# A change to a kernel

A Trainium2 kernel in raw Bass for eight cores. Each change is traced through the code before it is run; then its result is given, and at the end why.

## The inputs

The reference program's inputs, by name, type and shape, before any split over the cores:

~~~text
L0_attn_x: float32 [4, 4096, 1024]
L0_attn_wq: float32 [1024, 1024]
L0_attn_wk: float32 [256, 1024]
L0_attn_wv: float32 [256, 1024]
L0_attn_wo: float32 [1024, 1024]
L0_attn_q_norm_w: float32 [64]
L0_attn_k_norm_w: float32 [64]
L0_ffn_W_r: float32 [1024, 1024]
L0_ffn_W_k: float32 [1024, 1024]
L0_ffn_W_v: float32 [1024, 1024]
L0_ffn_mu_r: float32 [1024]
L0_ffn_mu_k: float32 [1024]
~~~

## The kernel

This version passes the check below. Parts that the changes do not touch are left out, as marked.

~~~python
import numpy as np
import concourse.bass as bass
import concourse.mybir as mybir
from concourse.bass_utils import run_bass_kernel_spmd
F32 = mybir.dt.float32
AF = mybir.ActivationFunctionType
ALU = mybir.AluOpType
AX = mybir.AxisListType
D = 1024
NCH = 8
NH = 16
B, L = 4, 4096
CORE_T = 2048
HALO = 16
TILE = 512
NT = CORE_T // TILE
KW = TILE + HALO
VW = TILE + 32
QB = 32
KB = 48
NPAIR = TILE // (2 * QB)
NEG = -1e30
NB = 11
SEG = 7
SLOTS = NB * SEG
NRING = 10
J_KV, J_Q, J_K, J_R, J_V, J_O = 0, 1, 3, 5, 7, 9
FIRST = {"xn": 0, "xk": 21, "xr": 35, "ka": 49, "o": 63}
TIDX = {"xn": 0, "xk": 1, "xr": 2, "ka": 3, "o": 4}
SEG_RAW = {0: 0, 2: 1, 5: 3}
SEG_S = {1: 2, 3: 3, 4: 1, 6: 4}
S_SEG = {1: 4, 2: 1, 3: 3, 4: 6}
def _mask(first):
    sl = np.array([2.0 ** (-0.5 * (h + 1)) for h in range(NH)], dtype=np.float64)
    m = np.full((4, QB, 2, 2, 2, KB), NEG, dtype=np.float64)
    for g in range(4):
        for par in range(2):
            for b in range(2):
                for i in range(QB):
                    for sub in range(2):
                        for j in range(i, i + 17):
                            if first and sub == 0 and j < 16:
                                continue
                            m[g, i, par, b, sub, j] = sl[4 * g + 2 * b + par] * (j - i - 16)
    return m.astype(np.float32).reshape(128, 8 * KB)
def _consts():
    c = {}
    c["ident"] = np.eye(128, dtype=np.float32)
    sel = np.zeros((128, 3 * 32), dtype=np.float32)
    selT = np.zeros((128, 3 * 128), dtype=np.float32)
    blk = np.zeros((128, 128), dtype=np.float32)
    for p in range(128):
        par = p // 64
        for a in range(3):
            sel[p, 32 * a + 2 * a + par] = 1.0 / 64.0
            for g in range(4):
                selT[32 * g + 2 * a + par, 128 * a + p] = 1.0 if a == 2 else 0.125
        blk[p, 64 * par: 64 * par + 64] = 1.0 / 64.0
    c["sel"], c["selT"], c["blk"] = sel, selT, blk
    return c
def build_program():
    nc = bass.Bass("TRN2", target_bir_lowering=False)
    inp = lambda name, shape: nc.dram_tensor(name, shape, F32, kind="ExternalInput").ap()
    xin = inp("xin", [D, HALO + CORE_T])
    yout = nc.dram_tensor("yout", [D, CORE_T], F32, kind="ExternalOutput").ap()
    w_raw = inp("w_raw", [NB * 4 * 128, 1024])
    w_sum = nc.dram_tensor("w_sum", [NB * 4 * 128, 1024], F32, kind="Internal").ap()
    c_ident = inp("c_ident", [128, 128])
    c_mask0 = inp("c_mask0", [128, 8 * KB])
    c_mask = inp("c_mask", [128, 8 * KB])
    c_sel = inp("c_sel", [128, 96])
    c_selT = inp("c_selT", [128, 384])
    c_blk = inp("c_blk", [128, 128])
    c_qnw = inp("c_qnw", [128, 1])
    c_knw = inp("c_knw", [128, 1])
    c_mur = inp("c_mur", [128, NCH])
    c_muk = inp("c_muk", [128, NCH])
    c_scal = inp("c_scal", [128, 2])
    sb = lambda name, shape: nc.alloc_sbuf_tensor(name, shape, F32).ap()
    pm = lambda name, shape: nc.alloc_psum_tensor(name, shape, F32).ap()
    xbuf = sb("xbuf", [128, NCH * TILE])
    xnbuf = sb("xnbuf", [128, NCH * (TILE + 1)])
    xrbuf = sb("xrbuf", [128, NCH * TILE])
    xkbuf = sb("xkbuf", [128, NCH * TILE])
# ... lines 85 to 97 left out
    pbuf = [sb("p0", [128, 512]), sb("p1", [128, 512])]
    ptbuf = sb("ptbuf", [128, 512])
    nmx = sb("nmx", [128, 8])
    psum_l = sb("psum_l", [128, 16])
    ident = sb("ident", [128, 128])
    sel = sb("sel", [128, 96])
    selT = sb("selT", [128, 384])
    blk = sb("blk", [128, 128])
    onesd = sb("onesd", [128, 128])
    qnw = sb("qnw", [128, 1])
    knw = sb("knw", [128, 1])
    mur = sb("mur", [128, NCH])
    muk = sb("muk", [128, NCH])
    scal = sb("scal", [128, 2])
    xhbuf = sb("xhbuf", [128, NCH * HALO])
    xhsq = sb("xhsq", [128, NCH * HALO])
    htmp = sb("htmp", [128, HALO])
    khsq = sb("khsq", [128, 2 * HALO])
    psA = pm("psA", [128, 512])
    psB = pm("psB", [128, 512])
    psC = pm("psC", [128, 512])
    psX = pm("psX", [128, 1024])
    psY = pm("psY", [128, 512])
    psZ = pm("psZ", [128, 1024])
    EPS_LN = scal[:, 0:1]
    EPS_RM = scal[:, 1:2]
    chunks = lambda b, w: b.rearrange("p (c t) -> p c t", t=w)
    X3 = chunks(xbuf, TILE)
    XNB = chunks(xnbuf, TILE + 1)
    XN = XNB[:, :, 1:TILE + 1]
    XP = XNB[:, :, 0:TILE]
    KA = XN
    XR3 = chunks(xrbuf, TILE)
    XK3 = chunks(xkbuf, TILE)
    Q3 = chunks(qbuf, TILE)
    R3 = chunks(rbuf, TILE)
# ... lines 134 to 138 left out
    XH3 = chunks(xhbuf, HALO)
    XHSQ3 = chunks(xhsq, HALO)
    KHSQ3 = chunks(khsq, HALO)
    xin3 = xin.rearrange("(c p) t -> p c t", p=128)
    yout3 = yout.rearrange("(c p) t -> p c t", p=128)
    SRC = {"xn": XN, "xk": XK3, "xr": XR3, "ka": KA, "o": Q3}
    BCAST = [psX[:, 0:512], psX[:, 512:1024], psY[:, 0:512], psZ[:, 512:1024]]
    stat = pbuf[0][:, 0:512]
    rows = pbuf[0][:, 0:512]
    def source(j):
        return "xn" if j < J_K else "xk" if j < J_R else "xr" if j < J_V else "ka" if j < J_O else "o"
    def out_view(j, m, n):
        if j == J_KV:
            return (K3, VT3)[m][:, :, HALO + 256 * n: HALO + 256 * n + 256]
        buf = Q3 if j < J_K else KA if j < J_R else R3
        c = 4 * m + 2 * ((j - 1) % 2)
        return buf[:, c:c + 2, 256 * n: 256 * n + 256]
# ... lines 156 to 161 left out
    def c11_scalar(t, j):
        return 7 * t + min(j + 1, 7)
    sem = lambda name: nc.semaphore(name).__enter__()
    with nc.Block() as block:
        d_const, d_mask, d_xh, d_y = sem("d_const"), sem("d_mask"), sem("d_xh"), sem("d_y")
        d_x0 = [sem("d_x0_%d" % i) for i in range(4)]
        d_x, d_xres = [sem("d_x0"), sem("d_x1")], [sem("d_xres0"), sem("d_xres1")]
        d_aux = sem("d_aux")
        d_w = [sem("d_w%d" % i) for i in range(NRING)]
        d_st = [sem("d_st%d" % i) for i in range(NRING)]
        t_seg, t_stat, t_halo, t_kvh, t_khms = sem("t_seg"), sem("t_stat"), sem("t_halo"), sem("t_kvh"), sem("t_khms")
        t_vtr, t_krms, t_qrms, t_rb = sem("t_vtr"), sem("t_krms"), sem("t_qrms"), sem("t_rb")
        t_qk, t_tr, t_pv = sem("t_qk"), sem("t_tr"), sem("t_pv")
        v_init, v_sum, v_fold, v_var, v_rstd, v_xm, v_xn = (sem("v_init"), sem("v_sum"), sem("v_fold"), sem("v_var"),
                                                           sem("v_rstd"), sem("v_xm"), sem("v_xn"))
        v_hvar, v_xh, v_kh = sem("v_hvar"), sem("v_xh"), sem("v_kh")
        v_xk, v_xr = sem("v_xk"), sem("v_xr")
        v_t = [sem("v_t%d" % (i + 1)) for i in range(4)]
        v_u2, v_c22a, v_c22, v_c21, v_c12, v_c11 = (sem("v_u2"), sem("v_c22a"), sem("v_c22"), sem("v_c21"),
                                                    sem("v_c12"), sem("v_c11"))
        v_hcopy, v_rrows, v_app = sem("v_hcopy"), sem("v_rrows"), sem("v_app")
# ... lines 183 to 187 left out
        s_v, s_ksq, s_qsq, s_rrows = sem("s_v"), sem("s_ksq"), sem("s_qsq"), sem("s_rrows")
        s_exp, s_pt, s_o = sem("s_exp"), sem("s_pt"), sem("s_o")
        g_stage, g_x = sem("g_stage"), sem("g_x")
        def sync_program(SY):
            for i in range(4):
                SY.dma_start(out=X3[:, 2 * i:2 * i + 2, :],
                             in_=xin3[:, 2 * i:2 * i + 2, HALO:HALO + TILE]).then_inc(d_x0[i], 16)
            def load(o):
                t, j, s = o // SLOTS, (o % SLOTS) // SEG, o % SEG
                if is_sum0(o):
                    return
                p = o - NRING
                if p >= 0:
                    SY.wait_ge(t_seg, p + 1)
                    if p < SLOTS:
                        if p % SEG == 0:
                            SY.wait_ge(v_sum, 4 * (p // SEG) + 3)
                        elif p % SEG in (1, 2):
                            SY.wait_ge(v_sum, 4 * (p // SEG) + 4)
                        if is_sum0(p):
                            SY.wait_ge(d_st[p % NRING], st_count(p))
                if s in SEG_RAW:
                    src = raw_dram(j, SEG_RAW[s])
                else:
                    src = sum_dram(j, SEG_S[s])
                    first = SEG * j + s
                    SY.wait_ge(d_st[first % NRING], st_count(first))
                SY.dma_start(out=opnd(o), in_=src).then_inc(d_w[o % NRING], 16)
            def load_aux(j):
                if j > 0:
                    SY.wait_ge(v_sum, 4 * (j - 1) + 3)
                    SY.wait_ge(t_kvh, 2)
                SY.dma_start(out=aux[:, :], in_=raw_dram(j, 2)).then_inc(d_aux, 16)
            def store_sum(j, i):
                o = SEG * j + S_SEG[i]
                SY.wait_ge(v_sum, 4 * j + i)
                SY.dma_start(out=sum_dram(j, i), in_=opnd(o)).then_inc(d_st[o % NRING], 16)
            def store_y(t, j):
                c = 2 * (j - J_O)
                SY.wait_ge(g_stage, 3 * (4 * t + j - J_V + 1))
                for m in range(2):
                    SY.dma_start(out=yout3[:, 4 * m + c:4 * m + c + 2, TILE * t:TILE * (t + 1)],
                                 in_=R3[:, 4 * m + c:4 * m + c + 2, :]).then_inc(d_y, 16)
            load(0)
            load(2)
            load_aux(0)
            load(5)
            SY.dma_start(out=mask0[:, :], in_=c_mask0[:, :]).then_inc(d_mask, 16)
            SY.dma_start(out=mask[:, :], in_=c_mask[:, :]).then_inc(d_mask, 16)
            load(7)
            for t in range(NT):
                for k in range(SLOTS):
# ... lines 240 to 250 left out
                            if b + 1 < NB:
                                load_aux(b + 1)
                        if s == 2:
                            store_sum(b, 4)
                    if 9 + g < SLOTS * NT and 9 + g != 7:
                        load(9 + g)
                    if k == 2 and t > 0:
                        store_y(t - 1, J_O + 1)
                    if k == 4 and t + 1 < NT:
                        SY.wait_ge(v_xn, 2 * t + 3)
                        for half in range(2):
                            SY.dma_start(out=X3[:, 4 * half:4 * half + 4, :],
                                         in_=xin3[:, 4 * half:4 * half + 4,
                                                  HALO + TILE * (t + 1):HALO + TILE * (t + 2)]).then_inc(d_x[half], 16)
                    if k == 49:
                        SY.wait_ge(t_seg, SLOTS * t + 49)
                        for c in (0, 4, 2, 6):
                            SY.dma_start(out=XR3[:, c:c + 2, :],
# ... lines 269 to 272 left out
            store_y(NT - 1, J_O + 1)
            SY.wait_ge(d_y, 16 * 4 * NT)
        def tensor_program(T):
            def ln_stat(t):
                T.wait_ge(v_fold, 2 * t + 1)
                T.matmul(psX[:, 0:512], onesd[:, :], XK3[:, 4, :], start=True, stop=True)
                T.wait_ge(v_fold, 2 * t + 2)
                T.matmul(psX[:, 512:1024], onesd[:, :], XK3[:, 0, :], start=True, stop=True).then_inc(t_stat, 1)
            def segment(t, k):
                j, s = k // SEG, k % SEG
# ... lines 283 to 290 left out
                if s == 0:
                    bank, mov = A3, src[:, 0:4, 0:256]
                    if name == "xn" and j == J_KV:
                        T.wait_ge(v_xn, 2 * t + 3 if t else 1)
                    elif j == J_K:
                        T.wait_ge(v_xk, 8 * t + 8)
# ... lines 297 to 300 left out
                    elif j == J_O:
                        T.wait_ge(s_o, NPAIR * t + NPAIR)
                    if bi > 0:
                        if 1 <= j <= J_V:
# ... lines 305 to 337 left out
                mm.then_inc(t_seg, 1)
            def qk(t, p):
                if p == 0:
                    T.wait_ge(v_app, 10 * t + 10)
                else:
                    T.wait_ge(v_sub, NPAIR * t + p)
                for sub in range(2):
                    qo = 2 * QB * p + QB * sub
                    for b in range(2):
                        for g in range(4):
                            for par in range(2):
                                col = 512 * par + 128 * b + 64 * sub
                                mm = T.matmul(psX[32 * g:32 * g + 32, col:col + KB],
                                              Q3[64 * par:64 * par + 64, 2 * g + b, qo:qo + QB],
                                              K3[64 * par:64 * par + 64, b, qo:qo + KB], start=True, stop=True,
                                              tile_position=(64 * par, 32 * g))
                mm.then_inc(t_qk, 1)
            def transposes(t, p):
                T.wait_ge(v_norm, NPAIR * t + p + 1)
                T.wait_ge(s_pt, NPAIR * t + p)
                for kv in range(4):
                    tr = T.transpose(psY[:, 128 * kv:128 * kv + 128], pbuf[p % 2][:, 128 * kv:128 * kv + 128],
                                     ident[:, :])
                tr.then_inc(t_tr, 1)
            def pv(t, p):
                T.wait_ge(s_pt, NPAIR * t + p + 1)
                T.wait_ge(s_o, NPAIR * t + p)
                for b in range(2):
                    for sub in range(2):
                        for par in range(2):
                            out = psZ[64 * par:64 * par + 64, 512 * sub:512 * sub + 256].rearrange(
                                "p (g b q) -> p g b q", g=4, b=2)[:, :, b, :]
                            vc = 256 * p + 128 * b + 64 * par
                            mm = T.matmul(out, vbuf[64 * sub:64 * sub + KB, vc:vc + 64],
                                          ptbuf[64 * sub:64 * sub + KB, 256 * par + 128 * b:256 * par + 128 * b + 128],
                                          start=True, stop=True, tile_position=(64 * sub, 64 * par))
                mm.then_inc(t_pv, 1)
            def rms_rows(ci, a, group, first, last):
                return T.matmul(psZ[32 * group:32 * group + 32, 0:512], sel[:, 32 * a:32 * a + 32], R3[:, ci, :],
                                start=first, stop=last, tile_position=(0, 32 * group), skip_group_check=True)
            def rms_bcast(group, a, out):
                return T.matmul(out, selT[32 * group:32 * group + 32, 128 * a:128 * a + 128],
                                rows[32 * group:32 * group + 32, :], start=True, stop=True,
                                tile_position=(32 * group, 0))
            def kv_halo(m):
                for co in range(2):
                    for ci in range(NCH):
                        w = (opnd(0) if ci < 4 else opnd(2)) if m == 0 else (aux if ci < 4 else opnd(5))
                        cc = 256 * (ci % 4) + 128 * co
                        mm = T.matmul(psZ[:, HALO * (2 * m + co):HALO * (2 * m + co) + HALO], w[:, cc:cc + 128],
                                      XH3[:, ci, :], start=(ci == 0), stop=(ci == NCH - 1))
                mm.then_inc(t_kvh, 1)
# ... lines 390 to 396 left out
            mm.then_inc(t_halo, 1)
            ln_stat(0)
            T.wait_ge(v_xh, 1)
            T.wait_ge(d_w[0], w_count(0))
            T.wait_ge(d_w[2], w_count(2))
            kv_halo(0)
            T.wait_ge(d_const, 16 * 9)
            for t in range(NT):
                for k in range(SLOTS):
                    if t == 0 and k == 1:
                        T.wait_ge(d_aux, 16)
                        T.wait_ge(d_w[5], w_count(5))
                        kv_halo(1)
                    if t == 0 and k == 2:
                        T.wait_ge(s_khsq, 1)
                        T.matmul(psZ[:, 64:96], blk[:, :], khsq[:, :], start=True, stop=True).then_inc(t_khms, 1)
                    if k == 9:
                        T.wait_ge(v_c21, NB * t + 1)
# ... lines 415 to 420 left out
                        for p in range(NPAIR):
                            for b in range(2):
                                col = 256 * (p % 4) + 128 * b
                                for sub in range(2):
                                    ko = 2 * QB * p + QB * sub
                                    tr = T.matmul((psX, psZ)[p // 4][64 * sub:64 * sub + 64, col:col + 128],
                                                  VT3[:, b, ko:ko + 64], ident[:, :], start=True, stop=True,
                                                  tile_position=(0, 64 * sub))
                        tr.then_inc(t_vtr, 1)
                    if k == 11:
                        T.wait_ge(s_v, t + 1)
                        T.wait_ge(s_ksq, t + 1)
                        rms_rows(6, 2, 0, True, False)
                        rms_rows(7, 2, 1, True, False).then_inc(t_krms, 1)
                    if k == 17:
                        T.wait_ge(s_qsq, 4 * t + 2)
                        for group, ci in enumerate((0, 1, 4, 5)):
                            rms_rows(ci, 0, group, group >= 2, False)
                    if k == 23:
                        T.wait_ge(s_qsq, 4 * t + 4)
                        for group, ci in enumerate((2, 3, 6, 7)):
                            mm = rms_rows(ci, 1, group, False, True)
                        mm.then_inc(t_qrms, 1)
                    if k == 25:
                        T.wait_ge(v_rrows, t + 1)
                        T.wait_ge(s_v, t + 1)
                        rms_bcast(0, 2, psX[:, 0:512])
                        rms_bcast(1, 2, psX[:, 512:1024])
                        rms_bcast(2, 0, psY[:, 0:512])
                        rms_bcast(3, 0, psZ[:, 512:1024]).then_inc(t_rb, 1)
                    if k == 26:
                        T.wait_ge(v_app, 10 * t + 4)
                        rms_bcast(0, 0, psX[:, 0:512])
                        rms_bcast(1, 0, psX[:, 512:1024])
                        rms_bcast(2, 1, psY[:, 0:512])
                        rms_bcast(3, 1, psZ[:, 512:1024]).then_inc(t_rb, 1)
                    if k == 27:
                        T.wait_ge(v_app, 10 * t + 8)
                        rms_bcast(0, 1, psX[:, 0:512])
                        rms_bcast(1, 1, psX[:, 512:1024]).then_inc(t_rb, 1)
                    if 29 <= k <= 50 and (k - 29) % 3 == 0:
                        qk(t, (k - 29) // 3)
                    if 32 <= k <= 53 and (k - 32) % 3 == 0:
                        transposes(t, (k - 32) // 3)
                    if 33 <= k <= 54 and (k - 33) % 3 == 0:
                        pv(t, (k - 33) // 3)
                    if k == 55 and t + 1 < NT:
                        T.wait_ge(v_sub, NPAIR * (t + 1))
                        ln_stat(t + 1)
                    segment(t, k)
        def vector_program(V):
            def make_sum(j, i):
# ... lines 473 to 493 left out
            def ln_fold(t, part):
                XKV = xkbuf.rearrange("p (s c t) -> p s c t", s=2, t=TILE)
                if part == 0:
                    V.wait_ge(s_sq, 2 * t + 4)
                    V.tensor_tensor(XK3[:, 0:4, :], XK3[:, 0:4, :], XK3[:, 4:8, :], op=ALU.add)
                elif part == 1:
                    V.tensor_tensor(XK3[:, 4:8, :], X3[:, 0:4, :], X3[:, 4:8, :], op=ALU.add)
                elif part == 2:
                    V.tensor_tensor(XKV[:, :, 0:2, :], XKV[:, :, 0:2, :], XKV[:, :, 2:4, :], op=ALU.add)
                else:
                    V.tensor_tensor(XKV[:, :, 0, :], XKV[:, :, 0, :], XKV[:, :, 1, :], op=ALU.add).then_inc(v_fold, 2)
            def ln_var(t):
                V.wait_ge(s_m2, t + 1)
                V.tensor_tensor(stat, psX[:, 512:1024], stat, op=ALU.subtract).then_inc(v_var, 1)
            def ln_rstd(t):
                V.wait_ge(s_std, t + 1)
                V.reciprocal(stat, stat)
            def ln_center(t, half):
                x = X3[:, 4 * half:4 * half + 4, :]
                V.wait_ge(s_m2, t + 1)
                V.tensor_tensor(x, x, psX[:, 0:512].unsqueeze(1).broadcast_to([128, 4, 512]),
                                op=ALU.subtract).then_inc(v_xm, 1)
            def ln_scale(t, half):
                V.tensor_tensor(XN[:, 4 * half:4 * half + 4, :], X3[:, 4 * half:4 * half + 4, :],
                                stat.unsqueeze(1).broadcast_to([128, 4, 512]), op=ALU.mult).then_inc(v_xn, 1)
            def shift_diff(half):
                c = slice(4 * half, 4 * half + 4)
                V.tensor_tensor(XR3[:, c, :], XN[:, c, :], XP[:, c, :], op=ALU.subtract)
            def mix(dst, mu, c, done):
                V.scalar_tensor_tensor(dst[:, c, :], XR3[:, c, :], mu[:, c:c + 1], XP[:, c, :],
                                       op0=ALU.mult, op1=ALU.add).then_inc(done, 1)
            def make_t(t, name, i):
                src = SRC[name]
# ... lines 527 to 573 left out
            def softmax_a(t, p):
                P3 = pbuf[p % 2].rearrange("p (s k) -> p s k", k=64)[:, :, 0:KB]
                P4 = pbuf[p % 2].rearrange("p (a s k) -> p a s k", a=2, k=64)[:, :, :, 0:KB]
                S4 = psX.rearrange("p (a s k) -> p a s k", a=2, k=64)[:, :, 0:4, 0:KB]
                m = mask0 if t == 0 and p == 0 else mask
                V.wait_ge(d_mask, 32)
                V.wait_ge(t_qk, NPAIR * t + p + 1)
                if NPAIR * t + p >= 2:
                    V.wait_ge(t_tr, NPAIR * t + p - 1)
                V.tensor_tensor(P4, S4, m.rearrange("p (a s k) -> p a s k", a=2, k=KB), op=ALU.add)
                V.drain()
                V.tensor_reduce(nmx[:, :], P3, axis=AX.X, op=ALU.max, negate=True)
                V.drain()
                V.tensor_tensor(P3, P3, nmx[:, :].unsqueeze(-1).broadcast_to([128, 8, KB]),
                                op=ALU.add).then_inc(v_sub, 1)
            def softmax_b(t, p):
                P3 = pbuf[p % 2].rearrange("p (s k) -> p s k", k=64)[:, :, 0:KB]
                V.wait_ge(s_exp, NPAIR * t + p + 1)
                V.tensor_reduce(psum_l[:, 0:8], P3, axis=AX.X, op=ALU.add)
                V.drain()
                V.reciprocal(psum_l[:, 8:16], psum_l[:, 0:8])
                V.drain()
                V.tensor_tensor(P3, P3, psum_l[:, 8:16].unsqueeze(-1).broadcast_to([128, 8, KB]),
                                op=ALU.mult).then_inc(v_norm, 1)
# ... lines 598 to 623 left out
            V.tensor_tensor(XH3, XH3, htmp[:, :].unsqueeze(1).broadcast_to([128, NCH, HALO]),
                            op=ALU.mult).then_inc(v_xh, 1)
            V.drain()
            V.tensor_copy(XNB[:, :, 0], XH3[:, :, HALO - 1])
# ... lines 628 to 632 left out
            V.tensor_tensor(XN[:, 0:4, 0:256], X3[:, 0:4, 0:256],
                            stat[:, 0:256].unsqueeze(1).broadcast_to([128, 4, 256]), op=ALU.mult).then_inc(v_xn, 1)
            V.reciprocal(stat[:, 256:512], stat[:, 256:512])
            V.drain()
            V.tensor_tensor(XN[:, 0:4, 256:512], X3[:, 0:4, 256:512],
                            stat[:, 256:512].unsqueeze(1).broadcast_to([128, 4, 256]), op=ALU.mult).then_inc(v_xn, 1)
            ln_center(0, 1)
            V.drain()
# ... lines 641 to 647 left out
            for t in range(NT):
                for k in range(SLOTS):
# ... lines 650 to 669 left out
                        make_t(t + 1, "xn", k - SLOTS + 2)
                    if k == 0:
                        if t > 0:
                            V.tensor_copy(K3[:, :, 0:HALO], K3[:, :, TILE:TILE + HALO])
                            V.tensor_copy(VT3[:, :, 0:HALO], VT3[:, :, TILE:TILE + HALO]).then_inc(v_hcopy, 1)
                    if t == 0 and k == 4:
                        V.wait_ge(d_const, 16 * 9)
                        V.wait_ge(s_khstd, 1)
                        V.reciprocal(khsq[:, :], khsq[:, :])
                        V.drain()
                        V.scalar_tensor_tensor(K3[:, :, 0:HALO], K3[:, :, 0:HALO], knw[:, 0:1], KHSQ3,
                                               op0=ALU.mult, op1=ALU.mult).then_inc(v_kh, 1)
                    if t == 0:
                        if k in (2, 3):
# ... lines 684 to 689 left out
                        mix(XR3, mur, k - 1, v_xr)
                    if k == 20:
                        V.tensor_copy(XNB[:, :, 0], XNB[:, :, TILE])
                    if k == 24:
                        V.wait_ge(s_rrows, t + 1)
                        V.reciprocal(rows, rows).then_inc(v_rrows, 1)
                    if k == 25:
                        V.wait_ge(t_rb, 3 * t + 1)
                        for c in range(2):
                            V.scalar_tensor_tensor(K3[:, c, HALO:KW], K3[:, c, HALO:KW], knw[:, 0:1],
                                                   psX[:, 512 * c:512 * c + 512], op0=ALU.mult,
                                                   op1=ALU.mult).then_inc(v_app, 1)
                        for c in range(2):
                            V.scalar_tensor_tensor(Q3[:, 4 + c, :], Q3[:, 4 + c, :], qnw[:, 0:1],
                                                   BCAST[2 + c], op0=ALU.mult,
                                                   op1=ALU.mult).then_inc(v_app, 1)
                    if k == 26:
                        V.wait_ge(t_rb, 3 * t + 2)
                        for c in range(4):
                            qc = (0, 1, 6, 7)[c]
                            V.scalar_tensor_tensor(Q3[:, qc, :], Q3[:, qc, :], qnw[:, 0:1], BCAST[c], op0=ALU.mult,
                                                   op1=ALU.mult).then_inc(v_app, 1)
                    if k == 27:
                        V.wait_ge(t_rb, 3 * t + 3)
                        for c in range(2):
                            V.scalar_tensor_tensor(Q3[:, 2 + c, :], Q3[:, 2 + c, :], qnw[:, 0:1],
                                                   psX[:, 512 * c:512 * c + 512], op0=ALU.mult,
                                                   op1=ALU.mult).then_inc(v_app, 1)
                    if 29 <= k <= 50 and (k - 29) % 3 == 0:
                        softmax_a(t, (k - 29) // 3)
                    if 30 <= k <= 51 and (k - 30) % 3 == 0:
                        softmax_b(t, (k - 30) // 3)
                    if t + 1 < NT:
                        if k in (40, 43, 46, 49):
                            ln_fold(t + 1, (40, 43, 46, 49).index(k))
                        if k == 56:
                            ln_var(t + 1)
                            ln_center(t + 1, 0)
# ... lines 728 to 742 left out
        def scalar_program(S):
# ... lines 744 to 775 left out
            def ln_square(t, half):
                c = slice(4 * half, 4 * half + 4)
                S.wait_ge(d_x[half], 16 * t)
                S.activation(XK3[:, c, :], X3[:, c, :], AF.Square).then_inc(s_sq, 1)
            def ln_m2(t):
                S.wait_ge(t_stat, t + 1)
                S.activation(stat, psX[:, 0:512], AF.Square).then_inc(s_m2, 1)
            def ln_std(t):
                S.wait_ge(v_var, t + 1)
                S.activation(stat, stat, AF.Sqrt, bias=EPS_LN).then_inc(s_std, 1)
            S.dma_start(out=XH3, in_=xin3[:, :, 0:HALO]).then_inc(d_xh, 16)
            for dst, src in [(scal, c_scal), (muk, c_muk), (mur, c_mur), (ident, c_ident), (sel, c_sel),
                             (selT, c_selT), (blk, c_blk), (qnw, c_qnw), (knw, c_knw)]:
                S.dma_start(out=dst[:, :], in_=src[:, :]).then_inc(d_const, 16)
            def square_quarter(i):
                S.wait_ge(d_x0[i], 16)
                S.activation(XK3[:, 2 * i:2 * i + 2, :], X3[:, 2 * i:2 * i + 2, :], AF.Square).then_inc(s_sq, 1)
            S.wait_ge(d_xh, 16)
            S.activation(XHSQ3, XH3, AF.Square).then_inc(s_hsq, 1)
            for i in range(3):
                square_quarter(i)
            S.wait_ge(t_halo, 1)
            S.activation(htmp[:, :], psY[:, 0:HALO], AF.Square).then_inc(s_hm2, 1)
            square_quarter(3)
            S.wait_ge(v_hvar, 1)
            S.wait_ge(d_const, 16 * 9)
            S.activation(htmp[:, :], htmp[:, :], AF.Sqrt, bias=EPS_LN).then_inc(s_hstd, 1)
            ln_m2(0)
            ln_std(0)
            for t in range(NT):
                for k in range(SLOTS):
                    if k > 0:
                        evacuate(t, k - 1)
                    if t == 0 and k == 1:
                        S.wait_ge(t_kvh, 2)
                        S.copy(K3[:, :, 0:HALO], psZ[:, 0:32].rearrange("p (c t) -> p c t", t=HALO)).then_inc(s_kvh, 1)
                        S.copy(VT3[:, :, 0:HALO],
                               psZ[:, 32:64].rearrange("p (c t) -> p c t", t=HALO)).then_inc(s_kvh, 1)
                        S.drain()
                        S.activation(KHSQ3, K3[:, :, 0:HALO], AF.Square).then_inc(s_khsq, 1)
                    if t == 0 and k == 2:
                        S.wait_ge(t_khms, 1)
                        S.activation(khsq[:, :], psZ[:, 64:96], AF.Sqrt, bias=EPS_RM).then_inc(s_khstd, 1)
                    if k == 9:
                        S.wait_ge(v_c12, NB * t + 1)
                        S.wait_ge(d_y, 16 * 4 * t)
                        S.drain()
                        S.activation(R3[:, 6:8, :], K3[:, :, HALO:KW], AF.Square).then_inc(s_ksq, 1)
                        S.wait_ge(t_vtr, t + 1)
                        S.copy(vbuf[:, 0:1024], psX[:, :])
                        S.copy(vbuf[:, 1024:2048], psZ[:, :]).then_inc(s_v, 1)
                    if k in (15, 21):
                        S.drain()
                    if k == 15:
                        S.wait_ge(v_c12, NB * t + 2)
                        S.activation(R3[:, 0:2, :], Q3[:, 0:2, :], AF.Square).then_inc(s_qsq, 1)
                        S.activation(R3[:, 4:6, :], Q3[:, 4:6, :], AF.Square).then_inc(s_qsq, 1)
                    if k == 21:
                        S.wait_ge(t_krms, t + 1)
                        S.wait_ge(v_c21, NB * t + 3)
                        S.activation(R3[:, 6:8, :], Q3[:, 6:8, :], AF.Square).then_inc(s_qsq, 1)
                        S.wait_ge(v_c12, NB * t + 3)
                        S.activation(R3[:, 2:4, :], Q3[:, 2:4, :], AF.Square).then_inc(s_qsq, 1)
                    if k == 23:
                        S.wait_ge(t_qrms, t + 1)
                        S.activation(rows, psZ[:, 0:512], AF.Sqrt, bias=EPS_RM).then_inc(s_rrows, 1)
                    if 32 <= k <= 53 and (k - 32) % 3 == 0:
                        p = (k - 32) // 3
                        S.wait_ge(t_tr, NPAIR * t + p + 1)
                        S.wait_ge(t_pv, NPAIR * t + p)
                        S.copy(ptbuf[:, :], psY[:, :]).then_inc(s_pt, 1)
                    if 29 <= k <= 50 and (k - 29) % 3 == 0:
                        p = (k - 29) // 3
                        P3 = pbuf[p % 2].rearrange("p (s k) -> p s k", k=64)[:, :, 0:KB]
                        S.wait_ge(v_sub, NPAIR * t + p + 1)
                        S.activation(P3, P3, AF.Exp).then_inc(s_exp, 1)
                    if 33 <= k <= 54 and (k - 33) % 3 == 0:
                        p = (k - 33) // 3
                        S.wait_ge(t_pv, NPAIR * t + p + 1)
                        S.copy(Q3[:, :, 2 * QB * p:2 * QB * p + 2 * QB].rearrange("p c (s q) -> p c s q", s=2),
                               psZ.rearrange("p (s c q) -> p c s q", s=2, q=QB)[:, 0:8, :, :]).then_inc(s_o, 1)
                    if t + 1 < NT:
                        if k in (37, 38):
                            if k == 37:
# ... lines 860 to 865 left out
        def gpsimd_program(G):
            for t in range(NT):
                for j in range(J_V, NB):
                    bi = NB * t + j
                    sub = (j - 1) % 2
                    if j < J_O:
# ... lines 872 to 876 left out
                        for done, m, n, st in ((v_c22, 1, 1, C22V), (v_c21, 1, 0, S1V), (v_c12, 0, 1, U2V)):
                            dst = out_view(j, m, n)
                            c = 4 * m + 2 * sub
                            G.wait_ge(done, bi + 1)
                            G.tensor_tensor(dst, dst, st, op=ALU.mult).then_inc(g_stage, 1)
                            G.drain()
                            G.tensor_tensor(dst, dst, XR3[:, c:c + 2, 256 * n:256 * n + 256],
# ... lines 884 to 895 left out
_NC_CACHE = [None]
def _operands(wt, cols):
    out = []
    for m in range(2):
        for kh in range(2):
            w = wt[512 * kh:512 * kh + 512, cols[m]:cols[m] + 256]
            out.append(w.reshape(4, 128, 256).transpose(1, 0, 2).reshape(128, 1024))
    return out
def kernel(L0_attn_x, L0_attn_wq, L0_attn_wk, L0_attn_wv, L0_attn_wo,
# ... lines 905 to 913 left out
            ops += _operands(wt, (256 * sub, 512 + 256 * sub))
    w_raw = f32c(np.concatenate(ops, axis=0))
    qnw = f32c(np.tile(np.asarray(L0_attn_q_norm_w), 2)[:, None])
    knw = f32c(np.tile(np.asarray(L0_attn_k_norm_w), 2)[:, None])
    mur = f32c(np.asarray(L0_ffn_mu_r).reshape(NCH, 128).T)
    muk = f32c(np.asarray(L0_ffn_mu_k).reshape(NCH, 128).T)
    scal = f32c(np.tile(np.array([1e-5, 0.01], dtype=np.float32), (128, 1)))
    cn = _consts()
    mask0, mask = _mask(True), _mask(False)
    in_maps = []
    for c in range(8):
        b, h = c // 2, c % 2
        xt = x[b].T
        if h == 0:
            xcore = np.concatenate(
                [np.zeros((D, HALO), dtype=np.float32), xt[:, :CORE_T]], axis=1)
        else:
            xcore = xt[:, CORE_T - HALO: 2 * CORE_T]
        in_maps.append({
            "xin": np.ascontiguousarray(xcore), "w_raw": w_raw,
            "c_ident": cn["ident"], "c_mask0": mask0 if h == 0 else mask, "c_mask": mask,
            "c_sel": cn["sel"], "c_selT": cn["selT"], "c_blk": cn["blk"],
            "c_qnw": qnw, "c_knw": knw, "c_mur": mur, "c_muk": muk, "c_scal": scal,
        })
    if _NC_CACHE[0] is None:
        _NC_CACHE[0] = build_program()
    nc = _NC_CACHE[0]
    res = run_bass_kernel_spmd(nc, in_maps, core_ids=list(range(8)))
# ... lines 942 to 947 left out
~~~

## The check

Each version is built for the chip and then run in the instruction-level simulator with its race detector on. The run must end, and the outputs must be finite and agree with the reference within bounds. A version can fail by a data race, a semaphore race, a deadlock, NaN or inf, wrong values, a read of memory that it has not written, or a refusal by the build. The simulator fills memory that was never written with NaN and refuses most reads of bytes that still belong to an earlier tile.

## Change 1, to the kernel above

~~~diff
--- before.py
+++ after.py
@@ -47,16 +47,13 @@
     c = {}
     c["ident"] = np.eye(128, dtype=np.float32)
     sel = np.zeros((128, 3 * 32), dtype=np.float32)
-    selT = np.zeros((128, 3 * 128), dtype=np.float32)
     blk = np.zeros((128, 128), dtype=np.float32)
     for p in range(128):
         par = p // 64
         for a in range(3):
-            sel[p, 32 * a + 2 * a + par] = 1.0 / 64.0
-            for g in range(4):
-                selT[32 * g + 2 * a + par, 128 * a + p] = 1.0 if a == 2 else 0.125
+            sel[p, 32 * a + 2 * a + par] = 1.0 / 64.0 if a == 2 else 1.0
         blk[p, 64 * par: 64 * par + 64] = 1.0 / 64.0
-    c["sel"], c["selT"], c["blk"] = sel, selT, blk
+    c["sel"], c["blk"] = sel, blk
     return c
 def build_program():
     nc = bass.Bass("TRN2", target_bir_lowering=False)
@@ -65,17 +62,17 @@
     yout = nc.dram_tensor("yout", [D, CORE_T], F32, kind="ExternalOutput").ap()
     w_raw = inp("w_raw", [NB * 4 * 128, 1024])
     w_sum = nc.dram_tensor("w_sum", [NB * 4 * 128, 1024], F32, kind="Internal").ap()
+    rr_dram = nc.dram_tensor("rr", [4, 32, TILE], F32, kind="Internal").ap()
     c_ident = inp("c_ident", [128, 128])
     c_mask0 = inp("c_mask0", [128, 8 * KB])
     c_mask = inp("c_mask", [128, 8 * KB])
     c_sel = inp("c_sel", [128, 96])
-    c_selT = inp("c_selT", [128, 384])
     c_blk = inp("c_blk", [128, 128])
     c_qnw = inp("c_qnw", [128, 1])
     c_knw = inp("c_knw", [128, 1])
     c_mur = inp("c_mur", [128, NCH])
     c_muk = inp("c_muk", [128, NCH])
-    c_scal = inp("c_scal", [128, 2])
+    c_scal = inp("c_scal", [128, 3])
     sb = lambda name, shape: nc.alloc_sbuf_tensor(name, shape, F32).ap()
     pm = lambda name, shape: nc.alloc_psum_tensor(name, shape, F32).ap()
     xbuf = sb("xbuf", [128, NCH * TILE])
@@ -101,14 +98,13 @@
     psum_l = sb("psum_l", [128, 16])
     ident = sb("ident", [128, 128])
     sel = sb("sel", [128, 96])
-    selT = sb("selT", [128, 384])
     blk = sb("blk", [128, 128])
     onesd = sb("onesd", [128, 128])
     qnw = sb("qnw", [128, 1])
     knw = sb("knw", [128, 1])
     mur = sb("mur", [128, NCH])
     muk = sb("muk", [128, NCH])
-    scal = sb("scal", [128, 2])
+    scal = sb("scal", [128, 3])
     xhbuf = sb("xhbuf", [128, NCH * HALO])
     xhsq = sb("xhsq", [128, NCH * HALO])
     htmp = sb("htmp", [128, HALO])
@@ -121,6 +117,7 @@
     psZ = pm("psZ", [128, 1024])
     EPS_LN = scal[:, 0:1]
     EPS_RM = scal[:, 1:2]
+    EPS_ROWS = scal[:, 2:3]
     chunks = lambda b, w: b.rearrange("p (c t) -> p c t", t=w)
     X3 = chunks(xbuf, TILE)
     XNB = chunks(xnbuf, TILE + 1)
@@ -142,7 +139,7 @@
     xin3 = xin.rearrange("(c p) t -> p c t", p=128)
     yout3 = yout.rearrange("(c p) t -> p c t", p=128)
     SRC = {"xn": XN, "xk": XK3, "xr": XR3, "ka": KA, "o": Q3}
-    BCAST = [psX[:, 0:512], psX[:, 512:1024], psY[:, 0:512], psZ[:, 512:1024]]
+    KNORM = [ptbuf, pbuf[1]]
     stat = pbuf[0][:, 0:512]
     rows = pbuf[0][:, 0:512]
     def source(j):
@@ -170,7 +167,8 @@
         d_w = [sem("d_w%d" % i) for i in range(NRING)]
         d_st = [sem("d_st%d" % i) for i in range(NRING)]
         t_seg, t_stat, t_halo, t_kvh, t_khms = sem("t_seg"), sem("t_stat"), sem("t_halo"), sem("t_kvh"), sem("t_khms")
-        t_vtr, t_krms, t_qrms, t_rb = sem("t_vtr"), sem("t_krms"), sem("t_qrms"), sem("t_rb")
+        t_vtr, t_krms, t_qrms = sem("t_vtr"), sem("t_krms"), sem("t_qrms")
+        d_rr, d_kn, d_qn = sem("d_rr"), sem("d_kn"), sem("d_qn")
         t_qk, t_tr, t_pv = sem("t_qk"), sem("t_tr"), sem("t_pv")
         v_init, v_sum, v_fold, v_var, v_rstd, v_xm, v_xn = (sem("v_init"), sem("v_sum"), sem("v_fold"), sem("v_var"),
                                                            sem("v_rstd"), sem("v_xm"), sem("v_xn"))
@@ -222,6 +220,23 @@
                 o = SEG * j + S_SEG[i]
                 SY.wait_ge(v_sum, 4 * j + i)
                 SY.dma_start(out=sum_dram(j, i), in_=opnd(o)).then_inc(d_st[o % NRING], 16)
+            def store_norms(t):
+                SY.wait_ge(v_rrows, t + 1)
+                SY.dma_start(out=rr_dram.rearrange("g r t -> (g r) t"), in_=rows).then_inc(d_rr, 16)
+            def load_norms(t):
+                SY.wait_ge(d_rr, 16 * (t + 1))
+                if t > 0:
+                    SY.wait_ge(t_pv, NPAIR * t)
+                for c in range(2):
+                    for par in range(2):
+                        SY.dma_start(out=KNORM[c][64 * par:64 * par + 64, :],
+                                     in_=rr_dram[c, 4 + par, :].unsqueeze(0).broadcast_to([64, TILE])
+                                     ).then_inc(d_kn, 16)
+                for a in range(2):
+                    for par in range(2):
+                        SY.dma_start(out=R3[64 * par:64 * par + 64, 4 * a:4 * a + 4, :],
+                                     in_=rr_dram[:, 2 * a + par, :].unsqueeze(0).broadcast_to([64, 4, TILE])
+                                     ).then_inc(d_qn, 16)
             def store_y(t, j):
                 c = 2 * (j - J_O)
                 SY.wait_ge(g_stage, 3 * (4 * t + j - J_V + 1))
@@ -254,6 +269,9 @@
                             store_sum(b, 4)
                     if 9 + g < SLOTS * NT and 9 + g != 7:
                         load(9 + g)
+                    if k == 25:
+                        store_norms(t)
+                        load_norms(t)
                     if k == 2 and t > 0:
                         store_y(t - 1, J_O + 1)
                     if k == 4 and t + 1 < NT:
@@ -375,10 +393,6 @@
             def rms_rows(ci, a, group, first, last):
                 return T.matmul(psZ[32 * group:32 * group + 32, 0:512], sel[:, 32 * a:32 * a + 32], R3[:, ci, :],
                                 start=first, stop=last, tile_position=(0, 32 * group), skip_group_check=True)
-            def rms_bcast(group, a, out):
-                return T.matmul(out, selT[32 * group:32 * group + 32, 128 * a:128 * a + 128],
-                                rows[32 * group:32 * group + 32, :], start=True, stop=True,
-                                tile_position=(32 * group, 0))
             def kv_halo(m):
                 for co in range(2):
                     for ci in range(NCH):
@@ -400,7 +414,7 @@
             T.wait_ge(d_w[0], w_count(0))
             T.wait_ge(d_w[2], w_count(2))
             kv_halo(0)
-            T.wait_ge(d_const, 16 * 9)
+            T.wait_ge(d_const, 16 * 8)
             for t in range(NT):
                 for k in range(SLOTS):
                     if t == 0 and k == 1:
@@ -441,29 +455,12 @@
                         for group, ci in enumerate((2, 3, 6, 7)):
                             mm = rms_rows(ci, 1, group, False, True)
                         mm.then_inc(t_qrms, 1)
-                    if k == 25:
-                        T.wait_ge(v_rrows, t + 1)
-                        T.wait_ge(s_v, t + 1)
-                        rms_bcast(0, 2, psX[:, 0:512])
-                        rms_bcast(1, 2, psX[:, 512:1024])
-                        rms_bcast(2, 0, psY[:, 0:512])
-                        rms_bcast(3, 0, psZ[:, 512:1024]).then_inc(t_rb, 1)
-                    if k == 26:
-                        T.wait_ge(v_app, 10 * t + 4)
-                        rms_bcast(0, 0, psX[:, 0:512])
-                        rms_bcast(1, 0, psX[:, 512:1024])
-                        rms_bcast(2, 1, psY[:, 0:512])
-                        rms_bcast(3, 1, psZ[:, 512:1024]).then_inc(t_rb, 1)
-                    if k == 27:
-                        T.wait_ge(v_app, 10 * t + 8)
-                        rms_bcast(0, 1, psX[:, 0:512])
-                        rms_bcast(1, 1, psX[:, 512:1024]).then_inc(t_rb, 1)
-                    if 29 <= k <= 50 and (k - 29) % 3 == 0:
-                        qk(t, (k - 29) // 3)
-                    if 32 <= k <= 53 and (k - 32) % 3 == 0:
-                        transposes(t, (k - 32) // 3)
+                    if 30 <= k <= 51 and (k - 30) % 3 == 0:
+                        qk(t, (k - 30) // 3)
                     if 33 <= k <= 54 and (k - 33) % 3 == 0:
-                        pv(t, (k - 33) // 3)
+                        transposes(t, (k - 33) // 3)
+                    if 34 <= k <= 55 and (k - 34) % 3 == 0:
+                        pv(t, (k - 34) // 3)
                     if k == 55 and t + 1 < NT:
                         T.wait_ge(v_sub, NPAIR * (t + 1))
                         ln_stat(t + 1)
@@ -673,7 +670,7 @@
                             V.tensor_copy(K3[:, :, 0:HALO], K3[:, :, TILE:TILE + HALO])
                             V.tensor_copy(VT3[:, :, 0:HALO], VT3[:, :, TILE:TILE + HALO]).then_inc(v_hcopy, 1)
                     if t == 0 and k == 4:
-                        V.wait_ge(d_const, 16 * 9)
+                        V.wait_ge(d_const, 16 * 8)
                         V.wait_ge(s_khstd, 1)
                         V.reciprocal(khsq[:, :], khsq[:, :])
                         V.drain()
@@ -693,32 +690,21 @@
                     if k == 24:
                         V.wait_ge(s_rrows, t + 1)
                         V.reciprocal(rows, rows).then_inc(v_rrows, 1)
-                    if k == 25:
-                        V.wait_ge(t_rb, 3 * t + 1)
+                    if k == 26:
+                        V.wait_ge(d_kn, 64 * (t + 1))
                         for c in range(2):
                             V.scalar_tensor_tensor(K3[:, c, HALO:KW], K3[:, c, HALO:KW], knw[:, 0:1],
-                                                   psX[:, 512 * c:512 * c + 512], op0=ALU.mult,
-                                                   op1=ALU.mult).then_inc(v_app, 1)
-                        for c in range(2):
-                            V.scalar_tensor_tensor(Q3[:, 4 + c, :], Q3[:, 4 + c, :], qnw[:, 0:1],
-                                                   BCAST[2 + c], op0=ALU.mult,
-                                                   op1=ALU.mult).then_inc(v_app, 1)
-                    if k == 26:
-                        V.wait_ge(t_rb, 3 * t + 2)
-                        for c in range(4):
-                            qc = (0, 1, 6, 7)[c]
-                            V.scalar_tensor_tensor(Q3[:, qc, :], Q3[:, qc, :], qnw[:, 0:1], BCAST[c], op0=ALU.mult,
-                                                   op1=ALU.mult).then_inc(v_app, 1)
-                    if k == 27:
-                        V.wait_ge(t_rb, 3 * t + 3)
-                        for c in range(2):
-                            V.scalar_tensor_tensor(Q3[:, 2 + c, :], Q3[:, 2 + c, :], qnw[:, 0:1],
-                                                   psX[:, 512 * c:512 * c + 512], op0=ALU.mult,
-                                                   op1=ALU.mult).then_inc(v_app, 1)
-                    if 29 <= k <= 50 and (k - 29) % 3 == 0:
-                        softmax_a(t, (k - 29) // 3)
+                                                   KNORM[c][:, :], op0=ALU.mult, op1=ALU.mult).then_inc(v_app, 1)
+                    if k in (27, 28):
+                        a = k - 27
+                        V.wait_ge(d_qn, 64 * t + 32 * a + 32)
+                        for g, c in enumerate(((0, 1, 4, 5), (2, 3, 6, 7))[a]):
+                            V.scalar_tensor_tensor(Q3[:, c, :], Q3[:, c, :], qnw[:, 0:1], R3[:, 4 * a + g, :],
+                                                   op0=ALU.mult, op1=ALU.mult).then_inc(v_app, 1)
                     if 30 <= k <= 51 and (k - 30) % 3 == 0:
-                        softmax_b(t, (k - 30) // 3)
+                        softmax_a(t, (k - 30) // 3)
+                    if 31 <= k <= 52 and (k - 31) % 3 == 0:
+                        softmax_b(t, (k - 31) // 3)
                     if t + 1 < NT:
                         if k in (40, 43, 46, 49):
                             ln_fold(t + 1, (40, 43, 46, 49).index(k))
@@ -785,7 +771,7 @@
                 S.activation(stat, stat, AF.Sqrt, bias=EPS_LN).then_inc(s_std, 1)
             S.dma_start(out=XH3, in_=xin3[:, :, 0:HALO]).then_inc(d_xh, 16)
             for dst, src in [(scal, c_scal), (muk, c_muk), (mur, c_mur), (ident, c_ident), (sel, c_sel),
-                             (selT, c_selT), (blk, c_blk), (qnw, c_qnw), (knw, c_knw)]:
+                             (blk, c_blk), (qnw, c_qnw), (knw, c_knw)]:
                 S.dma_start(out=dst[:, :], in_=src[:, :]).then_inc(d_const, 16)
             def square_quarter(i):
                 S.wait_ge(d_x0[i], 16)
@@ -798,7 +784,7 @@
             S.activation(htmp[:, :], psY[:, 0:HALO], AF.Square).then_inc(s_hm2, 1)
             square_quarter(3)
             S.wait_ge(v_hvar, 1)
-            S.wait_ge(d_const, 16 * 9)
+            S.wait_ge(d_const, 16 * 8)
             S.activation(htmp[:, :], htmp[:, :], AF.Sqrt, bias=EPS_LN).then_inc(s_hstd, 1)
             ln_m2(0)
             ln_std(0)
@@ -838,19 +824,19 @@
                         S.activation(R3[:, 2:4, :], Q3[:, 2:4, :], AF.Square).then_inc(s_qsq, 1)
                     if k == 23:
                         S.wait_ge(t_qrms, t + 1)
-                        S.activation(rows, psZ[:, 0:512], AF.Sqrt, bias=EPS_RM).then_inc(s_rrows, 1)
-                    if 32 <= k <= 53 and (k - 32) % 3 == 0:
-                        p = (k - 32) // 3
+                        S.activation(rows, psZ[:, 0:512], AF.Sqrt, bias=EPS_ROWS).then_inc(s_rrows, 1)
+                    if 33 <= k <= 54 and (k - 33) % 3 == 0:
+                        p = (k - 33) // 3
                         S.wait_ge(t_tr, NPAIR * t + p + 1)
                         S.wait_ge(t_pv, NPAIR * t + p)
                         S.copy(ptbuf[:, :], psY[:, :]).then_inc(s_pt, 1)
-                    if 29 <= k <= 50 and (k - 29) % 3 == 0:
-                        p = (k - 29) // 3
+                    if 30 <= k <= 51 and (k - 30) % 3 == 0:
+                        p = (k - 30) // 3
                         P3 = pbuf[p % 2].rearrange("p (s k) -> p s k", k=64)[:, :, 0:KB]
                         S.wait_ge(v_sub, NPAIR * t + p + 1)
                         S.activation(P3, P3, AF.Exp).then_inc(s_exp, 1)
-                    if 33 <= k <= 54 and (k - 33) % 3 == 0:
-                        p = (k - 33) // 3
+                    if 34 <= k <= 55 and (k - 34) % 3 == 0:
+                        p = (k - 34) // 3
                         S.wait_ge(t_pv, NPAIR * t + p + 1)
                         S.copy(Q3[:, :, 2 * QB * p:2 * QB * p + 2 * QB].rearrange("p c (s q) -> p c s q", s=2),
                                psZ.rearrange("p (s c q) -> p c s q", s=2, q=QB)[:, 0:8, :, :]).then_inc(s_o, 1)
@@ -917,7 +903,9 @@
     knw = f32c(np.tile(np.asarray(L0_attn_k_norm_w), 2)[:, None])
     mur = f32c(np.asarray(L0_ffn_mu_r).reshape(NCH, 128).T)
     muk = f32c(np.asarray(L0_ffn_mu_k).reshape(NCH, 128).T)
-    scal = f32c(np.tile(np.array([1e-5, 0.01], dtype=np.float32), (128, 1)))
+    scal = f32c(np.tile(np.array([1e-5, 0.01, 0.64], dtype=np.float32), (128, 1)))
+    for g in range(4):
+        scal[32 * g + 4:32 * g + 6, 2] = 0.01
     cn = _consts()
     mask0, mask = _mask(True), _mask(False)
     in_maps = []
@@ -932,7 +920,7 @@
         in_maps.append({
             "xin": np.ascontiguousarray(xcore), "w_raw": w_raw,
             "c_ident": cn["ident"], "c_mask0": mask0 if h == 0 else mask, "c_mask": mask,
-            "c_sel": cn["sel"], "c_selT": cn["selT"], "c_blk": cn["blk"],
+            "c_sel": cn["sel"], "c_blk": cn["blk"],
             "c_qnw": qnw, "c_knw": knw, "c_mur": mur, "c_muk": muk, "c_scal": scal,
         })
     if _NC_CACHE[0] is None:
~~~

### Trace

1. Hunks in order.
- `_consts`: `selT` goes; `sel` becomes 1.0 for a = 0, 1 and 1/64 for a = 2.
- DRAM: new `rr_dram` [4, 32, 512]; `c_selT` dropped; `c_scal` becomes [128, 3].
- SBUF: `selT` dropped; `scal` one column wider; `EPS_ROWS` names the column.
- `BCAST` replaced by `KNORM = [ptbuf, pbuf[1]]`.
- Semaphore `t_rb` goes; `d_rr`, `d_kn`, `d_qn` arrive.
- SY: `store_norms` and `load_norms`, called at k == 25.
- PE: `rms_bcast` and its k = 25, 26, 27 uses go; qk, transposes and pv each move one k later.
- V: normalisation at k = 26, 27, 28 from SBUF; softmax one k later.
- S: `d_const` counts 8; sqrt bias `EPS_ROWS`; copies and exp one k later.
- Host: third `scal` column 0.64, with 0.01 in rows 32g+4 and 32g+5.

2. Constants. The list loads scal, muk, mur, ident, sel, blk, qnw and knw: eight DMAs, so 128 = 16*8 is the full total in all three waits. `selT` has no printed reader left. SBUF shrinks by 1536 bytes per partition for `selT` and grows 4 for `scal`; no space question arises.

3. Arithmetic. For Q, `sel` sums 64 squares; sqrt(sum + 0.64) = 8*sqrt(mean + 0.01), whose reciprocal is 0.125/rms, the old 0.125 scale. For K, row 4+par holds the mean with bias 0.01, and the reciprocal carries scale 1. Do other rows divide by zero? Unused rows of `psZ` are sums of zero weights, giving sqrt(0.64); rows 4 and 5 of groups 2 and 3 give sqrt(0.01). All finite.

4. Row mapping. At k = 17, groups 0..3 take chunks 0, 1, 4, 5 with a = 0, so they land in rows 0 and 1. At k = 23, chunks 2, 3, 6, 7 with a = 1 land in rows 2 and 3. `load_norms` reads `rr_dram[:, 2 * a + par, :]` into `R3[64*par.., 4a:4a+4]`, and V pairs `((0, 1, 4, 5), (2, 3, 6, 7))[a]` with `R3[:, 4 * a + g, :]`. K uses groups 0 and 1, rows 4+par, into `KNORM[0]` and `KNORM[1]`. Destination shapes are [64, 512] and [64, 4, 512], matching the broadcasts. Both destinations sit in SBUF with dim 0 as the partition, and every instruction starts at partition 0 or 64. A repeated DMA source is allowed.

5. DRAM ordering. The store waits `v_rrows` t+1 and increments `d_rr` by 16; the loads wait `d_rr` 16*(t+1). One DMA per tile raises it, so that wait is exact. Could the next tile's store overwrite `rr_dram` while older loads read it? V waits for the whole `d_kn` total and for the last `d_qn` total, 64t+64, before continuing to the next `v_rrows`, so those reads are finished.

6. Reuse of `ptbuf` and `pbuf[1]`. For t = 1, SY waits `t_pv` 8: pv(0,7) has finished reading `ptbuf`, and it waited `s_pt`, which follows the transposes that read `pbuf[1]`. For t = 0 the printed lines show no earlier user. After V's K reads at k = 26, softmax_a(1) writes `pbuf[1]` only after its `t_qk` wait, and qk has waited for `v_app` 10, which counts those reads; the first S copy into `ptbuf` lies behind `v_norm`. `rows` is `pbuf[0]`, overwritten by softmax_a(0) at k = 30; V has passed `d_kn`, which SY raises only after `d_rr`, so the store has read it. This closes.

7. Reuse of `R3` as a destination. Its squares are read by rms_rows; `t_qrms`, `s_rrows`, `v_rrows` and `d_rr` chain these before the load. Old y stores out of R3 were covered by S's `d_y` wait at k = 9. Later R writes through `out_view` begin at j = 5, k = 35 and on; S by then has waited a `v_sub` that V raises after its k = 28 reads. Evacuate is partly unprinted, and nothing is assumed beyond that.

8. `d_kn`. Four DMAs per tile give 64, and V waits 64*(t+1) at k = 26. Every increment issued so far must arrive, so no partial state satisfies it.

9. `d_qn`. The order of issue is a = 0: par 0, par 1; a = 1: par 0, par 1, each `.then_inc(d_qn, 16)`, with no wait between any of the four. V waits `64 * t + 32 * a + 32`. At t = 0: 32 at k = 27, 64 at k = 28. At t = 1: 96, 128. At t = 3: 224, 256. Does 32 prove that the first two landed? The Trainium skill's DMA page says a DMA's completion is several increments from engines that finish independently, that completion is not FIFO per issuing engine, and that with two DMAs in flight on one semaphore a wait can pass on the later one's early increments. Here the wait for 32 can be met by, say, increments from the a = 1 pair while part of the a = 0 pair is still in flight.

10. Does anything else order a = 0 data before V's k = 27 read? V's earlier wait is `d_kn`, raised by DMAs issued before these; it says nothing of `d_qn` data. `d_rr` precedes the loads. No line closes it. The kernel's other split loads contrast: `d_x0` is a list of four semaphores, and `d_x` and `d_xres` are pairs. The second wait, 64t+64, is the full total and is sound. The fault arises at t = 0 and repeats each tile; its consequence would be V reading stale R3 (old squares) beside an unordered DMA write.

11. Remaining moves. `v_app` counts 2 + 4 + 4 = 10, so qk's `10 * t + 10` holds. PSUM: qk writes `psX` after V's steps, with no rms_bcast reader left; S's `vbuf` copies from `psX` and `psZ` precede s_qsq in S order, so s_rrows and `v_app` cover them. Removed `s_v` waits at k = 25 are thus covered; k = 11 also waits `s_v`. pv(7) and its S copy at k = 55 still come before J_O at k = 63, which waits `s_o`. ln_stat at k = 55 waits `v_sub` 8(t+1), raised at k = 51.

12. Deadlock? SY at k = 25 blocks on V's k = 24, with the call `load(34)` already issued, and at t = 0 PE has weights through segment 28 by then. V's new wait at k = 26 needs only SY's loads, whose `t_pv` wait concerns the previous tile. No cycle appears.

13. Weighing. Values, space, addressing and ordering elsewhere hold. The one fault is the partial wait on `d_qn`: four unordered DMAs on one counter, a wait that different increments can meet. The accompanying unordered R3 access is its consequence, so a semaphore race is the expected first report.

Verdict before the run: it fails with a semaphore race (chance of passing: 9 in 100).

### Result

The version failed with a semaphore race.

~~~text
SemaphoreRace: DVE (I-6307) waits for semaphore $143 d_qn >= 32, which can be met by SP (I-142) (incremented it to 16), SP (I-143) (incremented it to 32) and also by SP (I-144) (incremented it to 48), SP (I-145) (incremented it to 64): on hardware the wait may pass after either.
~~~

## Trying a fix

Step 9 found this. DVE I-6307 is V's k = 27 wait at t = 0 for `d_qn` 32; SP I-142 and I-143 are the a = 0 loads, I-144 and I-145 the a = 1 loads. Each a needs its own counter, so that both waits count complete totals.

~~~diff
--- before.py
+++ after.py
@@ -169,5 +169,5 @@
         t_seg, t_stat, t_halo, t_kvh, t_khms = sem("t_seg"), sem("t_stat"), sem("t_halo"), sem("t_kvh"), sem("t_khms")
         t_vtr, t_krms, t_qrms = sem("t_vtr"), sem("t_krms"), sem("t_qrms")
-        d_rr, d_kn, d_qn = sem("d_rr"), sem("d_kn"), sem("d_qn")
+        d_rr, d_kn, d_qn = sem("d_rr"), sem("d_kn"), [sem("d_qn0"), sem("d_qn1")]
         t_qk, t_tr, t_pv = sem("t_qk"), sem("t_tr"), sem("t_pv")
         v_init, v_sum, v_fold, v_var, v_rstd, v_xm, v_xn = (sem("v_init"), sem("v_sum"), sem("v_fold"), sem("v_var"),
@@ -237,5 +237,5 @@
                         SY.dma_start(out=R3[64 * par:64 * par + 64, 4 * a:4 * a + 4, :],
                                      in_=rr_dram[:, 2 * a + par, :].unsqueeze(0).broadcast_to([64, 4, TILE])
-                                     ).then_inc(d_qn, 16)
+                                     ).then_inc(d_qn[a], 16)
             def store_y(t, j):
                 c = 2 * (j - J_O)
@@ -698,5 +698,5 @@
                     if k in (27, 28):
                         a = k - 27
-                        V.wait_ge(d_qn, 64 * t + 32 * a + 32)
+                        V.wait_ge(d_qn[a], 32 * (t + 1))
                         for g, c in enumerate(((0, 1, 4, 5), (2, 3, 6, 7))[a]):
                             V.scalar_tensor_tensor(Q3[:, c, :], Q3[:, c, :], qnw[:, 0:1], R3[:, 4 * a + g, :],
~~~

Each `d_qn[a]` gains 32 per tile from two DMAs, and V waits for all of it. The next tile's increments follow `v_rrows`, which V raises after both waits, so tiles cannot mix. `d_rr` and `d_kn` already wait for full totals. One more semaphore is the only new resource. The remaining risk is a hidden fault on `R3`, `ptbuf` or `pbuf[1]` in left-out lines; the printed chains cover their reuse. Chance of passing: 88 in 100.

The patched version passed the check.

The run confirms that the split counters remove the race and that no second fault stood behind it in the simulator; the patched version was not run on a chip. The patch cures the fault: each wait now needs both DMAs of its own half and nothing more. It gives up only one more semaphore: V may still start at k = 27 while the a = 1 rows are in flight. Separate counters are not the only cure, so "Each a needs its own counter" says too much: a wait at k = 27 for the tile's full `64 * t + 64` on one counter would also be sound, but it would hold the a = 0 multiplications for the a = 1 rows.

## Why change 1 failed

The rule is that a wait for part of a counter's sum does not prove that particular DMAs have landed, while others, ordered neither after the wait nor after the increments it counts, can raise that counter; the Trainium skill's DMA page gives the ground. Before the change, PE alone raised `t_rb`, once after each group of `rms_bcast` matmuls, and matmuls complete in program order, so a partial count named its group.

A chip could be harmed too (not run): the multiplication could read `R3` before its rows land.

The trace in hindsight. Step 9 decided it, and its later waits of 96, 128, 224 and 256 recount correctly, as does step 8's 64 for `d_kn`. Step 12's "`load(34)` already issued" must be set beside the diff: the call `load(9 + g)` stands before `store_norms(t)`, so at k = 25 of the first tile the call has been made, though `load` returns at once there, since 34 is a sum that V makes. Step 7 rested partly on the unprinted evacuate and said so. The pass of the patched version settles, for the check, the doubts about `R3`, `ptbuf` and deadlock.

To carry over. When a change lets several DMAs raise one semaphore and waits for part of their sum, check whether the DMAs not yet needed can supply that part; if they can, give each group its own semaphore, issue the later group only after a wait for the earlier one, or wait for the full sum.
